# Reordering of the router selection, the last two attention normalisations and residuals, and the second LayerNorm of batches 4 to 7 on the Vector and GpSimd queues

A Trainium2 kernel in raw Bass, reviewed for correctness before it was run.

## The reference

~~~python
import numpy as np
import jax
import jax.numpy as jnp
def _softmax(x, axis=-1):
    return jax.nn.softmax(x, axis=axis)
def _gelu(x):
    return jax.nn.gelu(x, approximate=True)
def _silu(x):
    return jax.nn.silu(x)
def _sigmoid(x):
    return jax.nn.sigmoid(x)
def _layernorm(x, axis=-1, eps=1e-05):
    m = jnp.mean(x, axis=axis, keepdims=True)
    v = jnp.var(x, axis=axis, keepdims=True)
    return (x - m) / jnp.sqrt(v + eps)
def _scatter_add(tgt, idx, src, axis=0):
    return tgt.at[idx].add(src)
def _segment_sum(src, seg, n):
    return jax.ops.segment_sum(src, seg, n)
kernel_name = 'mk_xattn_ffn_d1_seqx_r8_7915dc'
def setup_inputs(seed: int=0):
    np.random.seed(seed)
    _w = jnp.asarray
    def _rec_inputs():
        import jax
        import jax.numpy as jnp
        _rk = jax.random.key(seed)
        x = 7.22e-05 + 1 * jax.random.normal(jax.random.fold_in(_rk, 1), (8, 128, 256), jnp.float32)
        _lenS = 128 - jax.random.randint(jax.random.fold_in(_rk, 7), (8,), 0, max(1, 128 // 4) + 1, jnp.int32)
        _lenS2 = 128 - jax.random.randint(jax.random.fold_in(_rk, 8), (8,), 0, max(1, 128 // 4) + 1, jnp.int32)
        _ctx_2048P = jax.random.normal(jax.random.fold_in(_rk, 11), (8, 16, 256), jnp.float32)
        _ctx_2048c = jax.random.dirichlet(jax.random.fold_in(_rk, 511), 0.3 * jnp.ones((16,), jnp.float32), (8, 128))
        _ctx_2048t = jnp.einsum('bsk,bkd->bsd', _ctx_2048c, _ctx_2048P)
        _ctx_2048t = _ctx_2048t * jax.lax.rsqrt(jnp.mean(jnp.square(_ctx_2048t)) + 1e-12) * 0.953939
        ctx_2048 = 4.13588e-05 + 0.999923 * (_ctx_2048t + 0.3 * jax.random.normal(jax.random.fold_in(_rk, 611), (8, 128, 256), jnp.float32))
        return (x, ctx_2048)
    x, ctx_2048 = _rec_inputs()
    def _L0_xattn_setup():
        import jax, jax.numpy as jnp
        import numpy as np
        N_HEAD = 8
        key = jax.random.key(seed)
        k1, k2, k3 = jax.random.split(key, 3)
        b, d, m = (4, 128, 256)
        c, n = (128, 256)
        q = jax.random.normal(k1, (b, d, m), dtype=jnp.float32)
        k = jax.random.normal(k2, (d // d * b, d, n), dtype=jnp.float32).reshape(b, d, n)
        v = jax.random.normal(k3, (b, c, n), dtype=jnp.float32)
        return {'q': q, 'k': k, 'v': v}
    _L0_xattn_all = _L0_xattn_setup()
    _L0_xattn_in = {k: v for k, v in _L0_xattn_all.items() if k in ()}
    del _L0_xattn_all
    def _L0_ffn_setup():
        import jax, jax.numpy as jnp
        import numpy as np
        B, S, D = (4, 256, 256)
        DFF = 704
        E, K, R = (8, 2, 16)
        SCALING = 32.0 / 16.0
        key = jax.random.key(seed)
        ks = jax.random.split(key, 12)
        s = lambda k, shape, scale: jax.random.normal(k, shape, dtype=jnp.float32) * scale
        return {'x': s(ks[0], (B, S, D), 1.0), 'Wg': s(ks[1], (DFF, D), 0.02), 'Wu': s(ks[2], (DFF, D), 0.02), 'Wd': s(ks[3], (D, DFF), 0.02), 'Wr': s(ks[4], (E, D), 0.02), 'Ag': s(ks[5], (E, R, D), 0.02), 'Bg': s(ks[6], (E, DFF, R), 0.02), 'Au': s(ks[7], (E, R, D), 0.02), 'Bu': s(ks[8], (E, DFF, R), 0.02), 'Ad': s(ks[9], (E, R, DFF), 0.02), 'Bd': s(ks[10], (E, D, R), 0.02)}
    _L0_ffn_all = _L0_ffn_setup()
    _L0_ffn_in = {k: v for k, v in _L0_ffn_all.items() if k in ('Wg', 'Wu', 'Wd', 'Wr', 'Ag', 'Bg', 'Au', 'Bu', 'Ad', 'Bd')}
    del _L0_ffn_all
    return {'x': x, 'ctx_2048': ctx_2048, 'L0_ffn_Wg': _L0_ffn_in['Wg'], 'L0_ffn_Wu': _L0_ffn_in['Wu'], 'L0_ffn_Wd': _L0_ffn_in['Wd'], 'L0_ffn_Wr': _L0_ffn_in['Wr'], 'L0_ffn_Ag': _L0_ffn_in['Ag'], 'L0_ffn_Bg': _L0_ffn_in['Bg'], 'L0_ffn_Au': _L0_ffn_in['Au'], 'L0_ffn_Bu': _L0_ffn_in['Bu'], 'L0_ffn_Ad': _L0_ffn_in['Ad'], 'L0_ffn_Bd': _L0_ffn_in['Bd']}
def reference(x, ctx_2048, L0_ffn_Wg, L0_ffn_Wu, L0_ffn_Wd, L0_ffn_Wr, L0_ffn_Ag, L0_ffn_Bg, L0_ffn_Au, L0_ffn_Bu, L0_ffn_Ad, L0_ffn_Bd):
    import jax
    import jax.numpy as jnp
    def _L0_xattn_ref(q, k, v):
        import jax, jax.numpy as jnp
        import numpy as np
        N_HEAD = 8
        b, d, m = q.shape
        c = v.shape[1]
        h = N_HEAD
        qh = q.reshape(b * h, d // h, m)
        kh = k.reshape(b * h, d // h, -1)
        vh = v.reshape(b * h, c // h, -1)
        scale = 1.0 / jnp.sqrt(jnp.asarray(d // h, dtype=q.dtype))
        qk = jnp.einsum('bdm,bdn->bmn', qh, kh) * scale
        sm = jax.nn.softmax(qk, axis=-1)
        ret = jnp.einsum('bmn,bcn->bcm', sm, vh)
        return ret.reshape(b, c, m)
    def _L0_ffn_ref(x, Wg, Wu, Wd, Wr, Ag, Bg, Au, Bu, Ad, Bd):
        import jax, jax.numpy as jnp
        import numpy as np
        B, S, D = (4, 256, 256)
        DFF = 704
        E, K, R = (8, 2, 16)
        SCALING = 32.0 / 16.0
        b, s, d = x.shape
        xf = x.reshape(-1, d)
        gate_base = xf @ Wg.T
        up_base = xf @ Wu.T
        base_out = jax.nn.silu(gate_base) * up_base @ Wd.T
        router_logits = xf @ Wr.T
        probs = jax.nn.softmax(router_logits.astype(jnp.float32), axis=-1)
        topw, topi = jax.lax.top_k(probs, K)
        topw = topw.astype(x.dtype)
        expert_w = jnp.sum(jax.nn.one_hot(topi, E, dtype=x.dtype) * topw[..., None], axis=1)
        def expert_step(acc, params):
            Ag_e, Bg_e, Au_e, Bu_e, Ad_e, Bd_e, we = params
            g_lora = xf @ Ag_e.T @ Bg_e.T * SCALING
            u_lora = xf @ Au_e.T @ Bu_e.T * SCALING
            h = jax.nn.silu(gate_base + g_lora) * (up_base + u_lora)
            d_delta = h @ Ad_e.T @ Bd_e.T * SCALING
            return (acc + d_delta * we[:, None], None)
        acc0 = jnp.zeros_like(base_out)
        acc, _ = jax.lax.scan(expert_step, acc0, (Ag, Bg, Au, Bu, Ad, Bd, expert_w.T))
        return (base_out + acc).reshape(b, s, d)
    x = x + _L0_xattn_ref(_layernorm(x, axis=-1), ctx_2048, ctx_2048)
    x = x + _L0_ffn_ref(_layernorm(x, axis=-1), L0_ffn_Wg, L0_ffn_Wu, L0_ffn_Wd, L0_ffn_Wr, L0_ffn_Ag, L0_ffn_Bg, L0_ffn_Au, L0_ffn_Bu, L0_ffn_Ad, L0_ffn_Bd)
    return x
_drawn_inputs = setup_inputs
def setup_inputs(seed=0):
    import zlib
    import numpy as np
    out = dict(_drawn_inputs(seed))
    spreads = {}
    factors = {'L0_ffn_Wr': 8.0,
     'L0_ffn_Ag': 8.0,
     'L0_ffn_Bg': 8.0,
     'L0_ffn_Au': 8.0,
     'L0_ffn_Bu': 8.0,
     'L0_ffn_Ad': 8.0,
     'L0_ffn_Bd': 8.0,
     'L0_ffn_Wd': 41.618}
    for name, (base, spread) in spreads.items():
        noise = np.random.default_rng([zlib.crc32(name.encode()), seed]).standard_normal(out[name].shape)
        drawn = base * np.exp(spread * noise) if base else spread * noise
        out[name] = jnp.asarray(drawn.astype(out[name].dtype))
    for name, factor in factors.items():
        out[name] = (out[name] * factor).astype(out[name].dtype)
    return out
~~~

## The kernel before

This version passed the check below.

Parts that the change does not touch are left out, as marked.

~~~python
from contextlib import ExitStack
import concourse.bass as bass
from concourse import mybir
F32 = mybir.dt.float32
F32R = mybir.dt.float32r
I32 = mybir.dt.int32
U32 = mybir.dt.uint32
ALU = mybir.AluOpType
ACT = mybir.ActivationFunctionType
AX = mybir.AxisListType
B, R, D = 8, 128, 256
H, HD = 8, 16
SCALE = float(HD) ** -0.5
F = 704
E, RANK = 8, 16
LORA = 2.0
EPS = 1e-5
NT = B * R
KD = D // 128
MT = (F + 127) // 128
TAIL = F - (MT - 1) * 128
C = 512
NC = NT // C
TC = C // 128
ORDER = [0, 2, 4, 6, 1, 3, 5, 7]
NQ = 3
NH = 4
LAG = 3
MAXROW = 96
RSQRT_SEED = 0x5F3759DF
RSQRT_STEPS = 12
PIECES = [("wr", KD * E), ("ag", KD * 128), ("au", KD * 128), ("wg", KD * MT * 128), ("wu", KD * (MT - 1) * 128),
          ("bg", MT * 128), ("bu", MT * 128), ("wd", MT * D), ("ad", MT * 128), ("bd", D)]
AT = {}
NW = 0
# ... lines 36 to 38 left out
WPARTS = 8
WP = NW // WPARTS
STACK_Q, STACK_K = (0, 0, 1), (0, 1, 0)
def parts_to(name):
    return -(-(AT[name] + dict(PIECES)[name]) // WP)
def xattn_lora_ffn_kernel(nc, x, ctx_in, ctxT, weights, sel, out):
# ... lines 45 to 48 left out
    scratch = nc.dram_tensor("scratch", [B, 4, R, D], F32, kind="Internal").ap()
    with ExitStack() as ctx:
        def sb(name, shape, dt=F32, to=None):
            return (to or ctx).enter_context(nc.sbuf_tensor(name, shape, dt))
        def sem(name):
            return ctx.enter_context(nc.semaphore(name))
        bank = [ctx.enter_context(nc.psum_tensor(f"bank{i}", [128, 512], F32)) for i in range(8)]
        S_BANK, ST_BANK, MAX_BANK, UZ_BANK = [bank[0], bank[1], bank[7]], bank[2:4], bank[4], bank[5:7]
        GU_BANK, O_BANK, D_BANK = [bank[0:2], bank[2:4]], bank[4:6], bank[6:8]
        LOGIT_BANK = [bank[4], bank[7]]
        Z_BANK = [[bank[0], bank[1]], [bank[3], bank[3]]]
        MASK_BANK = [[bank[4], bank[7], bank[4], bank[7]], [bank[3]] * 4]
# ... lines 61 to 80 left out
        Q = sb("Q", [128, NQ, H, D], F32R, to=att)
        K = sb("K", [128, NQ, H, D], F32R, to=att)
        V = sb("V", [128, 2, 2, H, 32], to=att)
        ones = sb("ones", [128, 2, 32], to=att)
        P = sb("P", [128, H, 2, D], to=att)
# ... lines 86 to 92 left out
        lT = sb("lT", [E, C])
        rev = sb("rev", [128, TC, E])
        lg = sb("lg", [128, TC, E])
        lg2 = sb("lg2", [128, TC, E])
        pr = sb("pr", [128, TC, E])
        tmp = sb("tmp", [128, TC, E])
        mcol = sb("mcol", [128, 6, TC])
        sels = sb("sels", [128, 4, TC, E])
        second = sb("second", [128, TC, E])
        z = sb("z", [128, 2, 2, C])
        wide = sb("wide", [128, 4, TC, E, RANK])
# ... lines 104 to 153 left out
        w_lo_done = sem("w_lo_done")
        ln2_stat = sem("ln2_stat")
        ln2_step = sem("ln2_step")
        xn_done = sem("xn_done")
        xT_ready = sem("xT_ready")
# ... lines 159 to 191 left out
        PASSES = [(0, 0), (1, 0), (0, 1)]
        STAGES = [(m, kind) for m0 in range(0, MT, 2) for kind in range(3) for m in (m0, m0 + 1)]
        NS = len(STAGES)
        READ, CHOSEN, SELECTED = 2, 12, 18
        def group(b):
            return min(b, 2) if b < 4 else 3
        def repeated(i):
            return sels[:, i, :, :].rearrange("p t (e a) -> p (t e) a", a=1).to_broadcast([128, TC * E, RANK])
        def wide_out(i):
            return wide[:, i, :, :, :].rearrange("p t e r -> p (t e) r")
# ... lines 202 to 207 left out
        def _(sp):
            def load(dst, src, g, done):
                b0, b1 = ((0, 1), (1, 2), (2, 4), (4, B))[g]
                sp.dma_start(dst[:, b0:b1, :], src[:, b0:b1, :]).then_inc(done[g], 16)
            def write_k(b):
                sp.wait_ge(lo_k, b + 1)
# ... lines 214 to 219 left out
            def stacks(b, buf, half0, halves, wrote, loaded):
# ... lines 221 to 223 left out
                elif b == 0:
                    sp.wait_ge(c_zero0k if buf is K else c_zero0q, 1)
                else:
                    sp.wait_ge(c_zero, 2 * b)
# ... lines 228 to 276 left out
                for o in range(2):
                    n = 2 * c + o
                    sp.wait_ge(y_done, n + 1)
                    sp.dma_start(ov[:, TC * c + 2 * o:TC * c + 2 * o + 2, :],
                                 y_sb[:, n % 2, :].rearrange("p (t d) -> p t d", d=D)).then_inc(s_out[n % 2], 16)
            sp.wait_ge(s_out[0], 16 * NC)
            sp.wait_ge(s_out[1], 16 * NC)
        @block.gpsimd
        def _(pool):
            def zero(buf, n, done):
                pool.memset(buf[:, n, :, :].bitcast(U32), 0).then_inc(done, 1)
            def low_k(b):
                if b >= 2:
                    pool.wait_ge(wrote_k[b % 2], 16 * (b // 2))
                pool.wait_ge(hi_k, b + 1)
                pool.tensor_tensor(split[:, b % 2, 3, :], c_sb[:, b, :], split[:, b % 2, 2, :].bitcast(F32),
                                   ALU.subtract).then_inc(lo_k, 1)
            def low_q(b):
                if b >= 2:
                    pool.wait_ge(wrote_q[b % 2], 16 * (b // 2))
                pool.wait_ge(hi_q, b + 1)
                pool.tensor_tensor(split[:, b % 2, 1, :], qf[:, b % 2, :], split[:, b % 2, 0, :].bitcast(F32),
                                   ALU.subtract).then_inc(lo_q, 1)
            def values(b):
                r = b % 2
                pool.wait_ge(s_ctxT[min(b // 2, 1)], 16)
                if b == 0:
                    pool.wait_ge(c_vzero, 1)
                if b >= 2:
                    pool.wait_ge(uz_done, 2 * (b - 1))
                src = ct_sb[:, b, :, :].rearrange("p k (g t c) -> p k g t c", t=2, c=HD)
                dst = V[:, r, :, :, :].rearrange("p k (g t) c -> p k g t c", t=2)
                pool.tensor_copy(dst[:, :, :, 0, 0:16], src[:, :, :, 0, :])
                pool.tensor_copy(dst[:, :, :, 1, 16:32], src[:, :, :, 1, :]).then_inc(v_ready, 1)
            def residual(b):
                pool.wait_ge(at_done, b + 1)
                if b == 0:
                    pool.wait_ge(c_sel, 1)
                pool.tensor_tensor(x1[:, b, :], x_sb[:, b, :], at[:, b % 2, :], ALU.add).then_inc(x1_done, 1)
            def low_w(w):
                cols = slice(w * WP, (w + 1) * WP)
                pool.wait_ge(w_hi_done, w + 1)
                pool.tensor_tensor(w_lo[:, cols], w_raw[:, w % 2, :], w_hi[:, cols].bitcast(F32),
                                   ALU.subtract).then_inc(w_lo_done, 1)
            def widen(c):
                pool.wait_ge(r_step, SELECTED * c + SELECTED)
                if c >= 1:
                    pool.wait_ge(mask_ready, 4 * c)
                for i in (2, 3):
                    pool.tensor_scalar(wide_out(i), repeated(i), LORA, None, ALU.mult).then_inc(wide_rest, 1)
            zero(Q, 0, c_zero0q)
            pool.memset(ident[:, :], 0.0).then_inc(c_ident, 1)
            pool.wait_ge(c_ident, 1)
            pool.affine_select(out=ident[:, :], in_=ident[:, :], compare_op=ALU.not_equal, fill=1.0, base=0,
                               pattern=[[-1, 128]], channel_multiplier=1).then_inc(c_ident, 1)
            low_k(0)
            low_k(1)
            pool.memset(ones[:, :, :], 0.0).then_inc(c_ones, 1)
            pool.wait_ge(c_ones, 1)
            pool.memset(ones[:, 0, 0:16], 1.0)
            pool.memset(ones[:, 1, 16:32], 1.0).then_inc(c_ones, 1)
            low_q(0)
            zero(K, 1, c_zero)
            zero(Q, 1, c_zero)
            low_k(2)
            low_q(1)
            zero(K, 2, c_zero)
            zero(Q, 2, c_zero)
            low_q(2)
            pool.memset(V[:, :, :, :, :], 0.0).then_inc(c_vzero, 1)
            values(0)
            low_k(3)
            low_q(3)
            for b in range(B):
                if 1 <= b and b + 3 < B:
                    low_k(b + 3)
                    low_q(b + 3)
                if b + 1 < B:
                    values(b + 1)
                if b >= 1:
                    residual(b - 1)
                    low_w(b - 1)
                if b == 6:
                    for e in range(E):
                        last = pool.memset(rev[:, :, e:e + 1], float(E - e))
                    last.then_inc(c_rev, 1)
            widen(0)
            residual(B - 1)
            low_w(WPARTS - 1)
            widen(1)
        @block.scalar
        def _(act):
            def high_k(b):
                act.wait_ge(s_ctx[group(b)], 16)
                if b >= 2:
                    act.wait_ge(wrote_k[b % 2], 16 * (b // 2))
                act.activation(split[:, b % 2, 2, :], c_sb[:, b, :], ACT.Copy).then_inc(hi_k, 1)
            def high_q(b):
                if b >= 2:
                    act.wait_ge(wrote_q[b % 2], 16 * (b // 2))
                act.wait_ge(qf_ready, b + 1)
                act.activation(split[:, b % 2, 0, :], qf[:, b % 2, :], ACT.Copy).then_inc(hi_q, 1)
            def high_w(w):
                act.wait_ge(s_w[w], 16)
                act.activation(w_hi[:, w * WP:(w + 1) * WP], w_raw[:, w % 2, :], ACT.Copy).then_inc(w_hi_done, 1)
            def max_rows(b):
                act.wait_ge(mt_ready, b + 1)
                if b >= 2:
                    act.wait_ge(rows_loaded[b % 2], 16 * (b // 2))
                act.activation(mx_rows[:, b % 2, :], MAX_BANK[0:16, 0:D], ACT.Copy).then_inc(mt_copied, 1)
                act.wait_ge(mt_copied, b + 1)
                if b >= NQ:
                    act.wait_ge(st_ready, H * (b - NQ + 1))
                act.dma_start(Q[MAXROW:MAXROW + 16, b % NQ, :, :].bitcast(F32),
                              mx_rows[:, b % 2, :].bitcast(F32).rearrange("p (a m) -> p a m", a=1).to_broadcast([16, H, D]))\
                    .then_inc(rows_loaded[b % 2], 16)
            def exp(b, i):
                n = H * b + i
                act.wait_ge(st_ready, n + 1)
                if n >= H:
                    act.wait_ge(uz_done, n // 4 - 1)
                act.activation(P[:, n % H, :, :], ST_BANK[n % 2][:, :], ACT.Exp, scale=SCALE).then_inc(exp_done, 1)
            def high_x(p):
                act.wait_ge(xT_ready, p + 1)
                act.activation(pair(xT_hi, p), turned(p), ACT.Copy).then_inc(xT_hi_done, 1)
            def copy_logits(c):
                act.wait_ge(lT_ready, c + 1)
                if c >= 1:
                    act.wait_ge(logits_ready, c)
                act.activation(lT[:, :], LOGIT_BANK[c][0:E, :], ACT.Copy).then_inc(lT_copied, 1)
            def copy_z(c, j):
                act.wait_ge(z_ready, 2 * c + j + 1)
                if c >= 1:
                    act.wait_ge(z_masked, 4 * c)
                act.activation(z_raw[:, j, :], Z_BANK[c][j][:, :], ACT.Copy).then_inc(z_copied, 1)
            def exp_logits(c):
                act.wait_ge(r_step, SELECTED * c + READ)
                if c >= 1:
                    act.wait_ge(r_step, SELECTED * c)
                act.activation(pr[:, :, :], lg[:, :, :], ACT.Exp).then_inc(r_exp, 1)
            def high_z(c, k):
                act.wait_ge(z_masked, 4 * c + k + 1)
                act.activation(z_hi[:, c, k // 2, k % 2, :], z[:, k // 2, k % 2, :], ACT.Copy).then_inc(z_hi_done, 1)
            def copy_mask(c, k):
                act.wait_ge(mask_ready, 4 * c + 2 + k + 1)
                act.activation(weight_mask[:, c, k, :], MASK_BANK[c][2 + k][:, :], ACT.Copy).then_inc(mask_copied, 1)
            def gate(n):
                m, kind = STAGES[n % NS]
                p = TAIL if m == MT - 1 else 128
                act.wait_ge(gu_ready, n + 1)
                if n >= 2:
                    act.wait_ge(hid_done, n - 1)
                act.activation(silu[0:p, n % 2, :], GU_BANK[m % 2][0][0:p, :], ACT.Silu).then_inc(silu_done, 1)
            def high_h(n):
                m, kind = STAGES[n % NS]
                p = TAIL if m == MT - 1 else 128
                act.wait_ge(hid_done, n + 1)
                if n >= NH:
                    act.wait_ge(down_done, n - NH + 1)
                act.activation(h_hi[0:p, n % NH, :], hid[0:p, n % 3, :], ACT.Copy).then_inc(h_hi_done, 1)
            def high_a(c, o):
                n = 2 * c + o
                act.wait_ge(low_sum, n + 1)
                if c >= 1:
                    act.wait_ge(o_ready, 2 * c)
                half = slice(o * C // 2, (o + 1) * C // 2)
                act.activation(a_hi[:, half], low[:, 0, half], ACT.Copy).then_inc(a_hi_done, 1)
# ... lines 444 to 490 left out
            for n in range(2, NC * NS):
                for step in (high_h, gate) if n in (NS, NC * NS - 1) else (gate, high_h):
                    step(n - (step is high_h))
                if n in (2, 4):
                    high_x(n // 2 + 1)
# ... lines 496 to 518 left out
        def _(pe):
# ... lines 520 to 645 left out
            def stage(c, i):
# ... lines 647 to 668 left out
                if kind == 0:
                    for wp, xp in PASSES:
                        for k in range(KD):
                            rhs = xT[xp][:, k, c * C:(c + 1) * C]
                            first = (wp, xp, k) == (0, 0, 0)
                            mm = pe.matmul(g[:, :], W(wp, "wg", (k * MT + m) * 128, 128), rhs,
                                           start=first, stop=False, skip_group_check=True)
                            if not tail:
                                mm = pe.matmul(u[:, :], W(wp, "wu", (k * (MT - 1) + m) * 128, 128), rhs,
                                               start=first, stop=False, skip_group_check=True)
# ... lines 679 to 712 left out
            def lora_out(c, o):
                pe.wait_ge(a_hi_done, 2 * c + o + 1)
                for wp, a in ((0, a_hi), (1, a_hi), (0, a_lo)):
                    if a is a_lo:
                        pe.wait_ge(a_lo_done, 2 * c + o + 1)
                    for t in (2 * o, 2 * o + 1):
# ... lines 719 to 815 left out
            for i in range(NS - LAG, NS):
                down(1, i)
            lora_out(1, 0)
            lora_out(1, 1)
        @block.vector
        def _(dve):
            def low_x(p):
                dve.wait_ge(xT_hi_done, p + 1)
                dve.tensor_tensor(pair(xT_lo, p), turned(p), pair(xT_hi, p).bitcast(F32), ALU.subtract)\
                    .then_inc(xT_lo_done, 1)
            def rsqrt_steps(which, b0, b1, done, before):
                cols = slice(b0, b1)
                v, t, y = nr_v[:, cols], nr_t[:, cols], rstd[:, which, cols]
                steps = [lambda: dve.tensor_scalar(v, mv[:, which, cols, 1], EPS, None, ALU.add),
                         lambda: dve.tensor_scalar(y.bitcast(U32), v.bitcast(U32), 1, None, ALU.logical_shift_right),
                         lambda: dve.tensor_scalar(y.bitcast(I32), y.bitcast(I32), -1, RSQRT_SEED, ALU.mult, ALU.add)]
                for _ in range(3):
                    steps += [lambda: dve.scalar_tensor_tensor(out=t, in0=y, scalar=-0.5, in1=y, op0=ALU.mult, op1=ALU.mult),
                              lambda: dve.tensor_tensor(t, t, v, ALU.mult),
                              lambda: dve.scalar_tensor_tensor(out=y, in0=t, scalar=1.5, in1=y, op0=ALU.add, op1=ALU.mult)]
                assert len(steps) == RSQRT_STEPS
                for n, step in enumerate(steps):
                    if n:
                        dve.wait_ge(done, before + n)
                    step().then_inc(done, 1)
                    yield
                dve.wait_ge(done, before + RSQRT_STEPS)
                yield
            def go_on(steps, n):
                for _ in range(n):
                    next(steps, None)
            def rsqrt(which, b0, b1, done, before):
                for _ in rsqrt_steps(which, b0, b1, done, before):
                    pass
                return before + RSQRT_STEPS
            def normalise(b):
                if b >= 4:
                    dve.wait_ge(xT_ready, (b - 4) // 2 + 1)
                dve.tensor_scalar(xn2[:, b % 4, :], x1[:, b, :], mv[:, 1, b, 0:1], rstd[:, 1, b:b + 1],
                                  ALU.subtract, ALU.mult).then_inc(xn_done, 1)
            def ln1_stats(b):
                dve.wait_ge(s_x[group(b)], 16)
                dve.bn_stats(stats[:, 0, b, :], x_sb[:, b, :]).then_inc(ln_stat, 1)
                dve.wait_ge(ln_stat, 2 * b + 1)
                dve.bn_aggr(mv[:, 0, b, :], stats[:, 0, b, :]).then_inc(ln_stat, 1)
            def q_full(b):
                if b >= 2:
                    dve.wait_ge(lo_q, b - 1)
                dve.tensor_scalar(qf[:, b % 2, :], x_sb[:, b, :], mv[:, 0, b, 0:1], rstd[:, 0, b:b + 1],
                                  ALU.subtract, ALU.mult).then_inc(qf_ready, 1)
            def maxima(b, i):
                n = H * b + i
                dve.wait_ge(s_ready, n + 1)
                if i == 0 and b >= 2:
                    dve.wait_ge(mx_lo, b - 1)
                dve.tensor_reduce(mx[:, b % 2, :, ORDER[i]], S_BANK[n % 3][:, :].rearrange("p (a n) -> p a n", a=2),
                                  AX.X, ALU.max).then_inc(max_done, 1)
            def max_split(b):
                r = b % 2
                dve.wait_ge(max_done, H * (b + 1))
                if b >= 2:
                    dve.wait_ge(mt_ready, b - 1)
                dve.tensor_copy(mx_split[:, r, :, 0, :], mx[:, r, :, :]).then_inc(mx_hi, 1)
                dve.wait_ge(mx_hi, b + 1)
                dve.tensor_tensor(mx_split[:, r, :, 1, :], mx[:, r, :, :], mx_split[:, r, :, 0, :].bitcast(F32),
                                  ALU.subtract).then_inc(mx_lo, 1)
            def norm(b):
                dve.wait_ge(uz_done, 2 * (b + 1))
                dve.reciprocal(rz[:, :], UZ_BANK[b % 2][:, D:2 * D]).then_inc(rz_done, 1)
                dve.wait_ge(rz_done, b + 1)
                if b >= 2:
                    dve.wait_ge(x1_done, b - 1)
                dve.tensor_tensor(at[:, b % 2, :], UZ_BANK[b % 2][:, 0:D], rz[:, :], ALU.mult).then_inc(at_done, 1)
            def ln2_stats(b):
                dve.wait_ge(x1_done, b + 1)
                dve.bn_stats(stats[:, 1, b, :], x1[:, b, :]).then_inc(ln2_stat, 1)
                dve.wait_ge(ln2_stat, 2 * b + 1)
                dve.bn_aggr(mv[:, 1, b, :], stats[:, 1, b, :]).then_inc(ln2_stat, 1)
            step = [0]
            def done(ins, beside=None):
                step[0] += 1
                ins.then_inc(r_step, 1)
                if beside is not None:
                    go_on(beside, 1)
                dve.wait_ge(r_step, step[0])
            def col(i):
                return mcol[:, i, :].rearrange("p (t a) -> p t a", a=1).to_broadcast([128, TC, E])
            def choose(c, beside=None):
                dve.wait_ge(logits_ready, c + 1)
                if c == 0:
                    dve.wait_ge(c_rev, 1)
                else:
                    dve.wait_ge(wide_rest, 2 * c)
                    dve.wait_ge(r_exp, c)
                lgt = LOGIT_BANK[c][:, 0:TC * E].rearrange("p (t e) -> p t e", e=E)
                done(dve.tensor_reduce(mcol[:, 0, :], lgt, AX.X, ALU.max), beside)
                done(dve.tensor_tensor(lg[:, :, :], lgt, col(0), ALU.subtract), beside)
                assert step[0] == SELECTED * c + READ
                done(dve.scalar_tensor_tensor(out=tmp[:, :, :], in0=lg[:, :, :], scalar=0.0, in1=rev[:, :, :],
                                              op0=ALU.is_ge, op1=ALU.mult), beside)
                done(dve.tensor_reduce(mcol[:, 1, :], tmp[:, :, :], AX.X, ALU.max), beside)
                done(dve.tensor_tensor(sels[:, 0, :, :], rev[:, :, :], col(1), ALU.is_equal), beside)
                done(dve.scalar_tensor_tensor(out=lg2[:, :, :], in0=sels[:, 0, :, :], scalar=-3e38, in1=lg[:, :, :],
                                              op0=ALU.mult, op1=ALU.add), beside)
                done(dve.tensor_reduce(mcol[:, 2, :], lg2[:, :, :], AX.X, ALU.max), beside)
                done(dve.tensor_tensor(tmp[:, :, :], lg2[:, :, :], col(2), ALU.is_ge), beside)
                done(dve.tensor_tensor(tmp[:, :, :], tmp[:, :, :], rev[:, :, :], ALU.mult), beside)
                done(dve.tensor_reduce(mcol[:, 3, :], tmp[:, :, :], AX.X, ALU.max), beside)
                done(dve.tensor_tensor(second[:, :, :], rev[:, :, :], col(3), ALU.is_equal), beside)
                done(dve.tensor_tensor(sels[:, 1, :, :], second[:, :, :], sels[:, 0, :, :], ALU.subtract), beside)
                assert step[0] == SELECTED * c + CHOSEN
                if c >= 1:
                    dve.wait_ge(mask_ready, 4 * c)
                for i in range(2):
                    dve.tensor_scalar(wide_out(i), repeated(i), LORA, None, ALU.mult).then_inc(wide_first, 1)
            def weigh(c):
                dve.wait_ge(r_exp, c + 1)
                done(dve.tensor_reduce(mcol[:, 4, :], pr[:, :, :], AX.X, ALU.add))
                done(dve.reciprocal(mcol[:, 5, :], mcol[:, 4, :]))
                done(dve.tensor_tensor(pr[:, :, :], pr[:, :, :], col(5), ALU.mult))
                done(dve.tensor_tensor(sels[:, 2, :, :], pr[:, :, :], sels[:, 0, :, :], ALU.mult))
                done(dve.tensor_tensor(sels[:, 3, :, :], pr[:, :, :], second[:, :, :], ALU.mult))
                done(dve.tensor_copy(mcol[:, 0, :], mcol[:, 5, :]))
                assert step[0] == SELECTED * (c + 1)
            def mask_z(c, d):
                dve.wait_ge(mask_ready, 4 * c + d + 1)
                dve.wait_ge(z_copied, 2 * c + 2)
                if c >= 1:
                    dve.wait_ge(z_hi_done, 4 * c)
                    dve.wait_ge(z_lo_done, 4 * c)
                for j in range(2):
                    dve.tensor_tensor(z[:, d, j, :], z_raw[:, j, :], MASK_BANK[c][d][:, :], ALU.mult).then_inc(z_masked, 1)
            def low_z(c, d):
                for j in range(2):
                    dve.wait_ge(z_hi_done, 4 * c + 2 * d + j + 1)
                    dve.tensor_tensor(z_lo[:, c, d, j, :], z[:, d, j, :], z_hi[:, c, d, j, :].bitcast(F32),
                                      ALU.subtract).then_inc(z_lo_done, 1)
            def gate(n):
                m, kind = STAGES[n % NS]
                tail = m == MT - 1
                p = TAIL if tail else 128
                dve.wait_ge(silu_done, n + 1)
                if n >= 3:
                    dve.wait_ge(h_hi_done, n - 2)
                    dve.wait_ge(h_lo_done, n - 2)
                up = GU_BANK[m % 2][0][64:128, :] if tail else GU_BANK[m % 2][1][:, :]
                dve.tensor_tensor(hid[0:p, n % 3, :], silu[0:p, n % 2, :], up, ALU.mult).then_inc(hid_done, 1)
            def low_h(n):
                m, kind = STAGES[n % NS]
                tail = m == MT - 1
                p = TAIL if tail else 128
                dve.wait_ge(h_hi_done, n + 1)
                dve.wait_ge(hid_done, n + 1)
                to = h_hi[64:128, n % NH, :] if tail else h_lo[:, n % NH, :]
                dve.tensor_tensor(to, hid[0:p, n % 3, :], h_hi[0:p, n % NH, :].bitcast(F32),
                                  ALU.subtract).then_inc(h_lo_done, 1)
            def down_rows0(c):
                dve.wait_ge(down_done, NS * c + NS - 2)
                dve.wait_ge(mask_copied, 2 * c + 2)
                if c >= 1:
                    dve.wait_ge(a_hi_done, 2 * c)
                dve.tensor_tensor(low[:, 0, :], D_BANK[0][:, :], weight_mask[:, c, 0, :], ALU.mult).then_inc(low_done, 1)
            def down_rows1(c, o):
                dve.wait_ge(down_done, NS * (c + 1))
                half = slice(o * C // 2, (o + 1) * C // 2)
                dve.tensor_tensor(low[:, 1, half], D_BANK[1][:, half], weight_mask[:, c, 1, half], ALU.mult)\
                    .then_inc(low_done, 1)
                dve.wait_ge(low_done, 3 * c + o + 2)
                dve.tensor_tensor(low[:, 0, half], low[:, 0, half], low[:, 1, half], ALU.add).then_inc(low_sum, 1)
            def low_a(c, o):
                half = slice(o * C // 2, (o + 1) * C // 2)
                dve.wait_ge(a_hi_done, 2 * c + o + 1)
                if c >= 1:
                    dve.wait_ge(o_ready, 2 * c)
                dve.tensor_tensor(a_lo[:, half], low[:, 0, half], a_hi[:, half].bitcast(F32), ALU.subtract)\
                    .then_inc(a_lo_done, 1)
            def final(c, o):
                dve.wait_ge(o_ready, 2 * c + o + 1)
                if c >= 1:
                    dve.wait_ge(s_out[o], 16 * c)
                b = TC * c + 2 * o
                dve.tensor_tensor(y_sb[:, o, :], x1[:, b:b + 2, :].rearrange("p b d -> p (b d)"), O_BANK[o][:, :],
                                  ALU.add).then_inc(y_done, 1)
            dve.memset(K[:, 0, :, :].bitcast(U32), 0).then_inc(c_zero0k, 1)
            ln1_stats(0)
            dve.wait_ge(ln_stat, 2)
            at_step = rsqrt(0, 0, 1, ln_step, 0)
            q_full(0)
            for b in range(1, 4):
                ln1_stats(b)
            dve.wait_ge(ln_stat, 8)
            at_step = rsqrt(0, 1, 4, ln_step, at_step)
            q_full(1)
            q_full(2)
            for i in range(H):
                maxima(0, i)
            max_split(0)
            q_full(3)
            for i in range(H):
                maxima(1, i)
            max_split(1)
            for b in range(4, B):
                ln1_stats(b)
            dve.wait_ge(ln_stat, 2 * B)
            rsqrt(0, 4, B, ln_step, at_step)
            q_full(4)
            q_full(5)
            for i in range(3):
                maxima(2, i)
            for b in range(1, B - 1):
                if b == 5:
                    dve.wait_ge(ln2_stat, 8)
                ln2 = rsqrt_steps(1, 0, 4, ln2_step, 0) if b == 5 else iter(())
                for i in range(3, H):
                    maxima(b + 1, i)
                    go_on(ln2, 1)
                    if b == 6 and i == 5:
                        low_x(0)
                max_split(b + 1)
                go_on(ln2, 1)
                norm(b - 1)
                if b == 6:
                    normalise(2)
                    normalise(3)
                go_on(ln2, 1)
                if b + 2 < B:
                    for i in range(3):
                        maxima(b + 2, i)
                        go_on(ln2, 1)
                ln2_stats(b - 1)
                if b + 5 < B:
                    q_full(b + 5)
                if b == 5:
                    go_on(ln2, RSQRT_STEPS)
                    normalise(0)
                    normalise(1)
            low_x(1)
            norm(B - 2)
            ln2_stats(B - 2)
            dve.wait_ge(ln2_stat, 2 * (B - 1))
            ln2 = rsqrt_steps(1, 4, B - 1, ln2_step, RSQRT_STEPS)
            choose(0, ln2)
            go_on(ln2, 1)
            weigh(0)
            for b in range(4, B - 1):
                normalise(b)
            mask_z(0, 0)
            mask_z(0, 1)
            norm(B - 1)
            low_z(0, 0)
            gate(0)
            ln2_stats(B - 1)
            low_z(0, 1)
            dve.wait_ge(ln2_stat, 2 * B)
            ln2 = rsqrt_steps(1, B - 1, B, ln2_step, 2 * RSQRT_STEPS)
            go_on(ln2, 2)
            low_h(0)
            go_on(ln2, 2)
            gate(1)
            go_on(ln2, RSQRT_STEPS)
            normalise(B - 1)
            for n in range(2, NC * NS):
                if n in (NS, NC * NS - 1):
                    low_h(n - 1)
                gate(n)
                if n == NS + 3:
                    final(0, 0)
                    final(0, 1)
                if n in (14, 15):
                    mask_z(1, n - 14)
                if n not in (NS, NC * NS - 1):
                    low_h(n - 1)
                if n in (2, 4):
                    low_x(n // 2 + 1)
                if n == 6:
                    choose(1)
                if n == 8:
                    weigh(1)
                if n == NS:
                    down_rows0(0)
                if n in (16, 18):
                    low_z(1, n // 2 - 8)
                if n == NS:
                    down_rows1(0, 0)
                    down_rows1(0, 1)
                if n == NS + 1:
                    low_a(0, 0)
                    low_a(0, 1)
            down_rows0(NC - 1)
            low_h(NC * NS - 1)
            for o in range(2):
                down_rows1(NC - 1, o)
            for o in range(2):
                low_a(NC - 1, o)
            for o in range(2):
                final(NC - 1, o)
_OUTS = [((8, 128, 256), "float32")]
def kernel(**inputs):
    import numpy as _np
    import concourse.bacc as _bacc
    from concourse import mybir as _mybir
    from concourse.bass_utils import run_bass_kernel_spmd as _run
    a = {k: _np.ascontiguousarray(v) for k, v in inputs.items()}
    ctx_in = a["ctx_2048"]
    def tiles(m, width):
        k = m.shape[0] // 128
        o = _np.zeros((128, k, width), m.dtype)
        o[:, :, :m.shape[1]] = m.reshape(k, 128, m.shape[1]).transpose(1, 0, 2)
        return o.reshape(128, k * width)
    full, tail = (MT - 1) * 128, TAIL
    wg, wu = a["L0_ffn_Wg"].T, a["L0_ffn_Wu"].T
    wg_l = _np.concatenate([wg, wu[:, full:]], axis=1)
    wu_l = wu[:, :full]
    ag = a["L0_ffn_Ag"].reshape(E * RANK, D).T
    au = a["L0_ffn_Au"].reshape(E * RANK, D).T
    bg = a["L0_ffn_Bg"].transpose(0, 2, 1).reshape(E * RANK, F)
    bu = a["L0_ffn_Bu"].transpose(0, 2, 1).reshape(E * RANK, F)
    pad = _np.zeros((E * RANK, tail), bg.dtype)
    bg_l = _np.concatenate([bg, pad], axis=1)
    bu_l = _np.concatenate([bu[:, :full], pad, bu[:, full:]], axis=1)
    def twice_tail(m):
        return tiles(_np.concatenate([m, m[full:]], axis=0), m.shape[1])
    wd_l = twice_tail(a["L0_ffn_Wd"].T)
    ad_l = twice_tail(a["L0_ffn_Ad"].reshape(E * RANK, F).T)
    bd_l = a["L0_ffn_Bd"].transpose(0, 2, 1).reshape(E * RANK, D)
    parts = {"wg": tiles(wg_l, MT * 128), "wu": tiles(wu_l, (MT - 1) * 128), "ag": tiles(ag, 128), "au": tiles(au, 128),
             "wr": tiles(a["L0_ffn_Wr"].T, E), "bg": bg_l, "bu": bu_l, "wd": wd_l, "ad": ad_l, "bd": bd_l}
    weights = _np.concatenate([parts[name] for name, _ in PIECES], axis=1)
    sel = _np.zeros((2, H, H, D), _np.float32)
    for h in range(H):
        sel[:, h, h, :] = -1.0
    arrays = {
        "x": a["x"], "ctx_in": ctx_in, "ctxT": _np.ascontiguousarray(ctx_in.transpose(0, 2, 1)),
        "weights": _np.ascontiguousarray(weights), "sel": sel.reshape(2 * H, H, D),
    }
    nc = _bacc.Bacc("TRN2", target_bir_lowering=False, num_devices=1)
    args = [nc.dram_tensor(n, v.shape, _mybir.dt.from_np(v.dtype), kind="ExternalInput").ap() for n, v in arrays.items()]
    for i, (shape, dtype) in enumerate(_OUTS):
        args.append(nc.dram_tensor(f"out_{i}", shape, _mybir.dt.from_np(_np.dtype(dtype)), kind="ExternalOutput").ap())
    xattn_lora_ffn_kernel(nc, *args)
# ... lines 1156 to 1158 left out
~~~

## The change

The change starts the router's expert selection for the first token chunk as soon as its logits are ready, instead of after the normalisation, residual and statistics of batch 6. `choose(0)` and `weigh(0)` now precede `norm(B - 2)`, which fills the wait for the masks. On GpSimd, `low_w(B - 2)` and `widen(0)` go ahead of `residual(B - 2)`. The second LayerNorm of batches 4 to 7 becomes one reciprocal-square-root chain after the first gates, so `choose` no longer interleaves another chain's steps.

~~~diff
--- before.py
+++ after.py
@@ -352,16 +352,18 @@
                     low_k(b + 3)
                     low_q(b + 3)
                 if b + 1 < B:
                     values(b + 1)
-                if b >= 1:
+                if 1 <= b < B - 1:
                     residual(b - 1)
                     low_w(b - 1)
                 if b == 6:
                     for e in range(E):
                         last = pool.memset(rev[:, :, e:e + 1], float(E - e))
                     last.then_inc(c_rev, 1)
+            low_w(B - 2)
             widen(0)
+            residual(B - 2)
             residual(B - 1)
             low_w(WPARTS - 1)
             widen(1)
         @block.scalar
@@ -891,39 +893,37 @@
                 dve.bn_stats(stats[:, 1, b, :], x1[:, b, :]).then_inc(ln2_stat, 1)
                 dve.wait_ge(ln2_stat, 2 * b + 1)
                 dve.bn_aggr(mv[:, 1, b, :], stats[:, 1, b, :]).then_inc(ln2_stat, 1)
             step = [0]
-            def done(ins, beside=None):
+            def done(ins):
                 step[0] += 1
                 ins.then_inc(r_step, 1)
-                if beside is not None:
-                    go_on(beside, 1)
                 dve.wait_ge(r_step, step[0])
             def col(i):
                 return mcol[:, i, :].rearrange("p (t a) -> p t a", a=1).to_broadcast([128, TC, E])
-            def choose(c, beside=None):
+            def choose(c):
                 dve.wait_ge(logits_ready, c + 1)
                 if c == 0:
                     dve.wait_ge(c_rev, 1)
                 else:
                     dve.wait_ge(wide_rest, 2 * c)
                     dve.wait_ge(r_exp, c)
                 lgt = LOGIT_BANK[c][:, 0:TC * E].rearrange("p (t e) -> p t e", e=E)
-                done(dve.tensor_reduce(mcol[:, 0, :], lgt, AX.X, ALU.max), beside)
-                done(dve.tensor_tensor(lg[:, :, :], lgt, col(0), ALU.subtract), beside)
+                done(dve.tensor_reduce(mcol[:, 0, :], lgt, AX.X, ALU.max))
+                done(dve.tensor_tensor(lg[:, :, :], lgt, col(0), ALU.subtract))
                 assert step[0] == SELECTED * c + READ
                 done(dve.scalar_tensor_tensor(out=tmp[:, :, :], in0=lg[:, :, :], scalar=0.0, in1=rev[:, :, :],
-                                              op0=ALU.is_ge, op1=ALU.mult), beside)
-                done(dve.tensor_reduce(mcol[:, 1, :], tmp[:, :, :], AX.X, ALU.max), beside)
-                done(dve.tensor_tensor(sels[:, 0, :, :], rev[:, :, :], col(1), ALU.is_equal), beside)
+                                              op0=ALU.is_ge, op1=ALU.mult))
+                done(dve.tensor_reduce(mcol[:, 1, :], tmp[:, :, :], AX.X, ALU.max))
+                done(dve.tensor_tensor(sels[:, 0, :, :], rev[:, :, :], col(1), ALU.is_equal))
                 done(dve.scalar_tensor_tensor(out=lg2[:, :, :], in0=sels[:, 0, :, :], scalar=-3e38, in1=lg[:, :, :],
-                                              op0=ALU.mult, op1=ALU.add), beside)
-                done(dve.tensor_reduce(mcol[:, 2, :], lg2[:, :, :], AX.X, ALU.max), beside)
-                done(dve.tensor_tensor(tmp[:, :, :], lg2[:, :, :], col(2), ALU.is_ge), beside)
-                done(dve.tensor_tensor(tmp[:, :, :], tmp[:, :, :], rev[:, :, :], ALU.mult), beside)
-                done(dve.tensor_reduce(mcol[:, 3, :], tmp[:, :, :], AX.X, ALU.max), beside)
-                done(dve.tensor_tensor(second[:, :, :], rev[:, :, :], col(3), ALU.is_equal), beside)
-                done(dve.tensor_tensor(sels[:, 1, :, :], second[:, :, :], sels[:, 0, :, :], ALU.subtract), beside)
+                                              op0=ALU.mult, op1=ALU.add))
+                done(dve.tensor_reduce(mcol[:, 2, :], lg2[:, :, :], AX.X, ALU.max))
+                done(dve.tensor_tensor(tmp[:, :, :], lg2[:, :, :], col(2), ALU.is_ge))
+                done(dve.tensor_tensor(tmp[:, :, :], tmp[:, :, :], rev[:, :, :], ALU.mult))
+                done(dve.tensor_reduce(mcol[:, 3, :], tmp[:, :, :], AX.X, ALU.max))
+                done(dve.tensor_tensor(second[:, :, :], rev[:, :, :], col(3), ALU.is_equal))
+                done(dve.tensor_tensor(sels[:, 1, :, :], second[:, :, :], sels[:, 0, :, :], ALU.subtract))
                 assert step[0] == SELECTED * c + CHOSEN
                 if c >= 1:
                     dve.wait_ge(mask_ready, 4 * c)
                 for i in range(2):
@@ -1049,32 +1049,28 @@
                     go_on(ln2, RSQRT_STEPS)
                     normalise(0)
                     normalise(1)
             low_x(1)
+            choose(0)
+            weigh(0)
             norm(B - 2)
-            ln2_stats(B - 2)
-            dve.wait_ge(ln2_stat, 2 * (B - 1))
-            ln2 = rsqrt_steps(1, 4, B - 1, ln2_step, RSQRT_STEPS)
-            choose(0, ln2)
-            go_on(ln2, 1)
-            weigh(0)
-            for b in range(4, B - 1):
-                normalise(b)
             mask_z(0, 0)
             mask_z(0, 1)
             norm(B - 1)
             low_z(0, 0)
             gate(0)
+            ln2_stats(B - 2)
             ln2_stats(B - 1)
             low_z(0, 1)
             dve.wait_ge(ln2_stat, 2 * B)
-            ln2 = rsqrt_steps(1, B - 1, B, ln2_step, 2 * RSQRT_STEPS)
+            ln2 = rsqrt_steps(1, 4, B, ln2_step, RSQRT_STEPS)
             go_on(ln2, 2)
             low_h(0)
             go_on(ln2, 2)
             gate(1)
             go_on(ln2, RSQRT_STEPS)
-            normalise(B - 1)
+            for b in range(4, B):
+                normalise(b)
             for n in range(2, NC * NS):
                 if n in (NS, NC * NS - 1):
                     low_h(n - 1)
                 gate(n)
~~~

## The check

The check is the build for the chip, then a run in the instruction-level simulator with its race detector on. The run must end, and the outputs must be finite and agree with the reference within bounds. The ways it can end:

A. it passes
B. a data race: two accesses to the same memory (SBUF, PSUM or DRAM) that nothing orders, a PSUM bank conflict among them
C. a semaphore race: a wait that different increments can meet, or an increment or clear that is not ordered with a wait and can change what the wait sees
D. deadlock or hang: instructions wait on each other for ever, whether the build finds the cycle, the simulator stops, or the run times out
E. NaN or inf turns up in an output or on the way
F. wrong values: finite, but they differ from the reference by more than the check allows
G. a read of memory that was never written or still holds another tile's data, or an access out of bounds
H. the build refuses the kernel: no space, an operand or instruction that the hardware rules do not allow, or a check of the builder such as low-precision accumulation
I. the chip stops the program with an error

## The review, before the run

Apart from the merged LayerNorm chain, only program order on two queues changes. Two kinds of fault are therefore likely: a new wait cycle, or an ordering that another engine had for free and now loses.

**Vector, `choose(0)` before `norm(6)`.**
- `choose(0)` waits for `logits_ready` 1 and `c_rev` 1; `weigh(0)` waits for `r_exp` 1.
- `c_rev` comes from GpSimd at b == 6, after `residual(5)` and `low_w(5)`. `residual(5)` needs `at_done` 6, given by `norm(5)` inside the loop.
- Logits need `low_x(1)`, which already preceded `norm(6)`.
- A cycle needs TensorE or ScalarE to want `at_done` 7 before the logits. `UZ_BANK` has two banks, so batch 7 should need only `norm(5)`. `exp(7, i)` needs `uz_done` 13 or 14, not `at_done`. Logits use bank 4, Z uses banks 0 and 1, and the first masks use banks 4 and 7. None is bank 5, which `norm(6)` reads.

**GpSimd.**
- The new order is `low_w(6)`, `widen(0)`, `residual(6)`, `residual(7)`, `low_w(7)`, `widen(1)`.
- Each of `residual` 0..7 and `low_w` 0..7 still runs once and in index order, so `x1_done` and `w_lo_done` keep their meaning.
- `widen(0)` needs `r_step` 18. That is 12 steps in `choose` plus 6 in `weigh`, none behind `residual(6)`.
- `norm(6)` waits for `x1_done` 5 and `norm(7)` for 6; both come from the loop (`residual(4)`, `residual(5)`). So the two `at` slots are safe.
- `ln2_stats(6)` and `ln2_stats(7)` need `x1_done` 7 and 8. By then Vector has passed `weigh(0)`, `norm(6)` and `norm(7)`, so GpSimd can supply both.

**Second LayerNorm.**
- `ln2_stats` still runs in order 0..7, so `2 * b + 1` matches, and the chain starts after `ln2_stat` 16.
- The first chain leaves `ln2_step` at 12. The new one has base `RSQRT_STEPS` and ends at 24.
- The generator yields 13 times. `go_on` advances 2, 2 and up to 12, so the closing wait is executed before `normalise`.
- `normalise(4..7)` keeps its `xT_ready` waits of 1, 1, 2 and 2 for the four `xn2` slots.

**Removing `beside`.** Every router step still waits for its own `r_step`. `choose(1)` already ran without interleaving and passed.

**Orderings lost.**
- `wide_first` no longer implies that `norm(6)` has finished.
- `z_masked`, `hid_done`, `h_lo_done` and `xn_done` 6 still do. The down projection into banks 4 to 7 consumes hidden values made after both norms.
- `wide_rest` no longer implies `residual(6)`, but the consumers of the masks do not read `x1`.
- Router buffers may share SBUF with the attention group `att`. `choose(0)` is then ordered against TensorE only through `logits_ready`, no longer through `uz_done` 14. `rev` and `lT` were already written without waiting for `norm(6)`, which suggests that these buffers do not overlap live attention data. The allocation lines are not shown in full.

**Least trusted place.** The transpose of batches 4 and 5 on TensorE is not shown. `xn_done` 5 and 6 used to come before `mask_z(0, 0)`; now they follow `gate(1)`, which needs `gu_ready` 2 through ScalarE. If TensorE waits for `xn_done` 6 before finishing stage 1, the engines block for ever. The consumers `high_x(2)` and `low_x(2)` sit at n == 2, after `gate(2)`. Pair 3 sits two stages later, and its last input already came after `gate(1)`. That spacing points to a transpose after stage 1, which is free of a cycle.

No formula, dtype or PSUM start flag changes, so the numerics stay the same.

Chances: A 0.78, B 0.07, C 0.01, D 0.10, E 0.01, F 0.01, G 0.01, H 0.01, I 0.00.

Forecast: A

## The result

The version failed with a data race.

~~~text
RaceCondition: Single-core race (core 0)
WRITE(rz) without proper synchronization with prior op READ(rz) which is DVE instruction #205, but this WRITE is only synchronized with DVE instructions through #204.
Prior Instruction I-2831 : DVE TensorTensor wait:S[x1_done]>=5 out=[dt.float32@at_set:[[512, 128], [1, 256]]] in=[dt.float32@bank5_set:[[512, 128], [1, 256]], dt.float32@rz_set:[[256, 128], [1, 256]]] op=AluOpType.mult  update:S[at_done]++1
Current Instruction I-2841 : DVE Reciprocal wait:S[uz_done]>=16 out=[dt.float32@rz_set:[[256, 128], [1, 256]]] in=[dt.float32@bank6_set+256:[[512, 128], [1, 256]]]  update:S[rz_done]++1
~~~

## The repair

A later version passed the same check. Against the failing version:

~~~diff
--- before.py
+++ after.py
@@ -877,18 +877,20 @@
                 dve.wait_ge(max_done, H * (b + 1))
                 if b >= 2:
                     dve.wait_ge(mt_ready, b - 1)
                 dve.tensor_copy(mx_split[:, r, :, 0, :], mx[:, r, :, :]).then_inc(mx_hi, 1)
                 dve.wait_ge(mx_hi, b + 1)
                 dve.tensor_tensor(mx_split[:, r, :, 1, :], mx[:, r, :, :], mx_split[:, r, :, 0, :].bitcast(F32),
                                   ALU.subtract).then_inc(mx_lo, 1)
             def norm(b):
                 dve.wait_ge(uz_done, 2 * (b + 1))
+                if b == B - 1:
+                    dve.wait_ge(at_done, b)
                 dve.reciprocal(rz[:, :], UZ_BANK[b % 2][:, D:2 * D]).then_inc(rz_done, 1)
                 dve.wait_ge(rz_done, b + 1)
                 if b >= 2:
                     dve.wait_ge(x1_done, b - 1)
                 dve.tensor_tensor(at[:, b % 2, :], UZ_BANK[b % 2][:, 0:D], rz[:, :], ALU.mult).then_inc(at_done, 1)
             def ln2_stats(b):
                 dve.wait_ge(x1_done, b + 1)
                 dve.bn_stats(stats[:, 1, b, :], x1[:, b, :]).then_inc(ln2_stat, 1)
                 dve.wait_ge(ln2_stat, 2 * b + 1)
~~~

## Why

The fault is a write after read on `rz`, both accesses on the Vector engine, with no semaphore wait left between them that confirms the read.

`norm(b)` uses one scratch buffer for every batch: `dve.reciprocal(rz[:, :], ...)` writes it, and `dve.tensor_tensor(at[:, b % 2, :], UZ_BANK[b % 2][:, 0:D], rz[:, :], ALU.mult).then_inc(at_done, 1)` reads it. `at` has two slots by `b % 2`, and `rz` has no slot index. So the next batch's reciprocal may write `rz` only once the previous multiply is known to be done. Inside `norm` nothing says so. `rz_done` is raised by the reciprocal, ahead of the multiply, and its wait and the `x1_done` wait stand after the reciprocal, the latter reaching two batches back.

Before the change the order came first from the next call. `ln2_stats(b)` starts with `dve.wait_ge(x1_done, b + 1)`. On GpSimd, `residual(b)` raises `x1_done` only after `pool.wait_ge(at_done, b + 1)`, and `at_done` is the multiply's own increment. So `ln2_stats(b)` also confirmed the multiply of `norm(b)`. In the loop each `norm(b - 1)` is followed by `ln2_stats(b - 1)` in the same trip, which covers batches 0 to 5. After the loop the old code had `norm(B - 2)` followed by `ln2_stats(B - 2)`, which covered batch 6. The old LayerNorm chain, `choose(0)` and `weigh(0)` came next, still before `norm(B - 1)`, and their `ln2_step` and `r_step` waits were further waits on Vector work issued after that multiply.

The change moves `ln2_stats(B - 2)` and the chain behind `norm(B - 1)` and `gate(0)`, and `choose(0)` and `weigh(0)` ahead of `norm(B - 2)`. Between the two norms only `mask_z(0, 0)` and `mask_z(0, 1)` remain. They wait for `mask_ready` 1 and 2 and for `z_copied` 2, and in the lines shown none of these follows from `norm(6)`. Then `norm(7)` waits for `uz_done` 16 and writes `rz` at once.

The message fits number by number:
- The prior instruction waits for `x1_done` 5, which is `b - 1` for b = 6, and reads bank5, which is `UZ_BANK[0]`. It is the multiply of `norm(6)`.
- The current one waits for `uz_done` 16, which is `2 * (b + 1)` for b = 7, and reads bank6 from column 256. It is the reciprocal of `norm(7)`.
- "only synchronized with DVE instructions through #204" stops one short of the multiply, #205. That fits the `rz_done` 7 wait being the last confirmation of Vector's own work. It also shows that the `uz_done` 16 wait brings no order after #205.

The repair adds, before the reciprocal, `if b == B - 1:` and `dve.wait_ge(at_done, b)`. For b = 7 this waits for `at_done` 7. `at_done` gets one increment per `norm`, so the value 7 means that the multiply of `norm(6)` has completed. That is a real cure: the wait is on the last reader of the buffer, through an increment attached to that instruction. It cannot deadlock, because `norm(6)` is earlier in the same queue. Batches 1 to 6 need no such wait, since the loop's `ln2_stats` still stands between them.

These two lines are the whole repair, and the version with them passed. So the change introduces no other fault the check sees. The early `choose(0)` and the merged LayerNorm chain do have a share in this one, since each took waits on Vector's own later work out from between the two norms. Nothing in the message points to the removed `beside` or the GpSimd reordering. Putting `ln2_stats(B - 2)` back before `norm(B - 1)` should also restore the order, at the price of a wait for `residual(6)` at that point (not run). A second `rz` slot should remove this race too, if there is space for it (not run).

The evidence does not show whether any value would have come out wrong without the repair, as the check stopped at the race.

## On a chip

Harm on a chip is not shown and looks unlikely: four `mask_z` multiplies lie between the read and the overwrite on Vector's in-order queue, and the Trainium skill's page "VectorE: DVE Perf Modes" describes a pipeline flush after each operation. The same page measures stale same-engine reads only for read after write, and there one intervening Vector operation removed them, so for this write after read it offers no direct measurement.

## The review in hindsight

The step that stopped short is "`norm(6)` waits for `x1_done` 5 and `norm(7)` for 6; both come from the loop (`residual(4)`, `residual(5)`). So the two `at` slots are safe." The statement about `at` is right, but `norm` has a second buffer, `rz`, which the review never names. It did not ask what orders the first write of `norm(7)` after the last read of `norm(6)`.

The same numbers held the answer: `x1_done` 6 reaches back only to `norm(5)`, and it is waited for after the reciprocal, so no wait on Vector's own work in `norm(7)` confirms `norm(6)`'s read of an unindexed `rz[:, :]` before the write.

The section "Orderings lost" asked the right question, but of signals to other engines and of memory shared with the attention group. It did not ask what the calls that moved out from between the two norms had ordered on Vector itself. "`ln2_stats` still runs in order 0..7, so `2 * b + 1` matches" checked that call's counts, not what its `dve.wait_ge(x1_done, b + 1)` had been guarding. Its deadlock suspicion over the transpose was not borne out: the repaired version, with the same order, passed.

## What to carry to other kernels

When a call is moved in an engine's queue, list each wait inside it and ask what else that wait was ordering, because a scratch buffer may be protected only by a neighbouring function's wait. For each single-slot buffer that one engine reads and then rewrites, find the wait between the last read and the next write; this race detector does not accept program order on the Vector queue. Check every buffer of a repeated helper, not only the one with slot indices, and check the calls after the loop separately from those inside it.
